# A change to a kernel

A Trainium2 kernel in raw Bass. Each change is traced through the code before it is run; then its result is given, and at the end why.

## The inputs

From the reference program:

~~~python
kernel_name = 'mk_adaln_d1_jaxref_r8_1b7f66'
_drawn_inputs = setup_inputs
def setup_inputs(seed: int=0):
    np.random.seed(seed)
    _w = jnp.asarray
    def _L0_attn_setup():
        import jax, jax.numpy as jnp
        import numpy as np
        B, T, C = (2, 256, 128)
        DIM, H = (128, 16)
        HD = DIM // H
        key = jax.random.key(seed)
        ks = jax.random.split(key, 6)
        s_in = 1.0 / np.sqrt(C)
        s_proj = 1.0 / np.sqrt(DIM)
        return {'x': jax.random.normal(ks[0], (B, T, C), dtype=jnp.float32), 'Wqkv': jax.random.normal(ks[1], (C, 3 * DIM), dtype=jnp.float32) * s_in, 'bqkv': jnp.zeros((3 * DIM,), dtype=jnp.float32), 'r_sigma': jnp.float32(0.1), 'Wproj': jax.random.normal(ks[2], (DIM, C), dtype=jnp.float32) * s_proj, 'bproj': jnp.zeros((C,), dtype=jnp.float32)}
    _L0_attn_in = _L0_attn_setup()
    def _L0_ffn_setup():
        import jax, jax.numpy as jnp
        import numpy as np
        B, T, D_IN, D_OUT = (4, 256, 128, 128)
        N_EXPERTS, N_ACTIVE = (8, 2)
        key = jax.random.key(seed)
        k1, k2, k3, k4, k5 = jax.random.split(key, 5)
        s_in = 1.0 / np.sqrt(D_IN)
        x = jax.random.normal(k1, (B, T, D_IN), dtype=jnp.float32)
        w_router = jax.random.uniform(k2, (N_EXPERTS, D_IN), jnp.float32, -s_in, s_in)
        b_router = jax.random.uniform(k3, (N_EXPERTS,), jnp.float32, -s_in, s_in)
        w_experts = jax.random.uniform(k4, (N_EXPERTS, D_OUT, D_IN), jnp.float32, -s_in, s_in)
        b_experts = jax.random.uniform(k5, (N_EXPERTS, D_OUT), jnp.float32, -s_in, s_in)
        return {'x': x, 'w_router': w_router, 'b_router': b_router, 'w_experts': w_experts, 'b_experts': b_experts}
    _L0_ffn_in = _L0_ffn_setup()
    _L0_c = _w((lambda *s: np.random.randn(*s).astype(np.float32) * 0.05)(16, 128))
    _L0_wmod = _w((lambda *s: np.random.randn(*s).astype(np.float32) * 0.05)(128, 6 * 128) * 128 ** (-0.5))
    _d = {'L0_attn_x': _L0_attn_in['x'], 'L0_attn_Wqkv': _L0_attn_in['Wqkv'], 'L0_attn_bqkv': _L0_attn_in['bqkv'], 'L0_attn_r_sigma': _L0_attn_in['r_sigma'], 'L0_attn_Wproj': _L0_attn_in['Wproj'], 'L0_attn_bproj': _L0_attn_in['bproj'], 'L0_ffn_w_router': _L0_ffn_in['w_router'], 'L0_ffn_b_router': _L0_ffn_in['b_router'], 'L0_ffn_w_experts': _L0_ffn_in['w_experts'], 'L0_ffn_b_experts': _L0_ffn_in['b_experts'], 'L0_c': _L0_c, 'L0_wmod': _L0_wmod}
    _x0 = _d['L0_attn_x']
    _d['L0_attn_x'] = jax.random.normal(jax.random.fold_in(jax.random.key(seed), 1), (16, 256, 128), dtype=_x0.dtype)
    del _x0
    return _d
def setup_inputs(seed=0):
    import zlib
    import numpy as np
    out = dict(_drawn_inputs(seed))
    spreads = {'L0_attn_bqkv': (0.0, 0.1), 'L0_attn_bproj': (0.0, 0.614)}
    factors = {'L0_ffn_b_experts': 8.0}
    for name, (base, spread) in spreads.items():
        noise = np.random.default_rng([zlib.crc32(name.encode()), seed]).standard_normal(out[name].shape)
        drawn = base * np.exp(spread * noise) if base else spread * noise
        out[name] = jnp.asarray(drawn.astype(out[name].dtype))
    for name, factor in factors.items():
        out[name] = (out[name] * factor).astype(out[name].dtype)
    return out
~~~

## The kernel

This version passes the check below. Parts that the changes do not touch are left out, as marked.

~~~python
from contextlib import ExitStack
import concourse.bass as bass
from concourse import mybir
F32 = mybir.dt.float32
F32R = mybir.dt.float32r
U32 = mybir.dt.uint32
ALU = mybir.AluOpType
ACT = mybir.ActivationFunctionType
AX = mybir.AxisListType
LN_EPS = 1e-5
GATE_MIN = 0.25
def adaln_block(nc, x, w_qkv, b_qkv, sigma, w_proj, b_proj, w_router, b_router, w_experts, b_experts, cond, w_mod, out):
    NB, T, C = x.shape
    P = 128
    NT = T // P
    NE = w_router.shape[0]
    HD = 8
    H = C // HD
    R = 4
# ... lines 20 to 22 left out
    NC = 4
    EC = NE // NC
    STEPS = NE * NT
# ... lines 26 to 30 left out
    with ExitStack() as ctx:
        def sb(name, shape, dt=F32):
            return ctx.enter_context(nc.sbuf_tensor(name, shape, dt))
        def sem(name):
            return ctx.enter_context(nc.semaphore(name))
        scores = ctx.enter_context(nc.psum_tensor("scores", [P, R, NT * T], F32))
        att_ps = ctx.enter_context(nc.psum_tensor("att_ps", [P, 512], F32))
        ffn_ps = ctx.enter_context(nc.psum_tensor("ffn_ps", [P, 512], F32))
        mid_ps = ctx.enter_context(nc.psum_tensor("mid_ps", [P, 512], F32))
        qkv_ps = ctx.enter_context(nc.psum_tensor("qkv_ps", [P, 512], F32))
        x_all = sb("x_all", [P, NB, NT * C])
        rb_all = sb("rb_all", [P, NB, 3 * C])
        ident = sb("ident", [P, P])
# ... lines 44 to 67 left out
        shift_col = sb("shift_col", [P, 2, NB])
# ... lines 69 to 82 left out
        xn = sb("xn", [P, 2, NT * C])
        h1 = sb("h1", [P, T])
        qkf = sb("qkf", [P, 2, T])
        sq = sb("sq", [P, 2, T])
        hl = sb("hl", [P, 4, T], F32R)
        norm_hi = sb("norm_hi", [P, T], F32R)
        norm_parts = sb("norm_parts", [P, T], F32R)
        st = sb("st", [P, 2, G, 2 * T], F32R)
        vpad = sb("vpad", [P, 2, NT, H, VH])
        probs = sb("probs", [P, G, R, NT * T])
        o_sb = sb("o_sb", [P, T])
        wg = sb("wg", [P, C])
        x2n = sb("x2n", [P, 2, NT * C])
        h2 = sb("h2", [P, T])
        h2_hi = sb("h2_hi", [P, 2, T], F32R)
        h2_lo = sb("h2_lo", [P, 2, T], F32R)
# ... lines 99 to 103 left out
        mask_t = sb("mask_t", [2 * NE, T], F32R)
# ... lines 105 to 136 left out
        vpad1_ok = sem("vpad1_ok")
# ... lines 138 to 165 left out
        h1_ok = sem("h1_ok")
# ... lines 167 to 175 left out
        v_ok = sem("v_ok")
# ... lines 177 to 181 left out
        o_ok = sem("o_ok")
# ... lines 183 to 185 left out
        x1_ok = sem("x1_ok")
# ... lines 187 to 193 left out
        h2_parts = sem("h2_parts")
# ... lines 195 to 197 left out
        logit_ok = sem("logit_ok")
        top_ok = sem("top_ok")
        topi_ok = sem("topi_ok")
        eq_ok = sem("eq_ok")
        mask_ok = sem("mask_ok")
        m_ps = sem("m_ps")
        m_sb = sem("m_sb")
        b_ps = sem("b_ps")
        acc_init = sem("acc_init")
        f_ps = sem("f_ps")
        acc_step = sem("acc_step")
        gated_ok = sem("gated_ok")
        res_ok = sem("res_ok")
        prod_ok = sem("prod_ok")
        sum_ok = sem("sum_ok")
        bias_sb_ok = sem("bias_sb_ok")
        bias_res = sem("bias_res")
        last_gated = sem("last_gated")
# ... lines 216 to 228 stand in the diff
            return mid_ps if b < NB - 1 else scores[:, 2, :]
        def b_bank(b):
            return mid_ps[:, 0:NT * C] if b < NB - 1 else scores[:, 2, 0:NT * C]
        def norm_tile(b):
            return (slice(0, NN), slice(0, T)) if b == 0 else (slice(0, P), slice(0, P))
        def stacked(b):
            return 16 * (7 * (b // 2 + 1) - (2 if b % 2 == 0 else 0))
        def steps(b, n):
            return STEPS * b + n - (STEPS // 2 if b == NB - 1 else 0)
        hl_f = hl[:, :, :].bitcast(F32)
        st_f = st[:, :, :, :].bitcast(F32)
        np_f = norm_parts[:, :].bitcast(F32)
        block = ctx.enter_context(nc.Block())
        @block.sync
        def _(sp):
# ... lines 244 to 256 left out
            def stack(b):
# ... lines 258 to 268 left out
                if b == 0:
                    sp.dma_start(st_f[11:P:16, par, :, T:2 * T], np_f[NN // 2:NN, :]).then_inc(done, 16)
                else:
                    for t in range(NT):
                        sp.dma_start(st_f[3:P:16, par, :, t * P:(t + 1) * P], np_f[2 * t * ROWS:(2 * t + 1) * ROWS, 0:P]).then_inc(done, 16)
                        sp.dma_start(st_f[11:P:16, par, :, T + t * P:T + (t + 1) * P],
# ... lines 275 to 295 left out
        def _(pool):
            nc.gpsimd.memset(ident[:, :], 0.0).then_inc(ident_z, 1)
            pool.wait_ge(ident_z, 1)
            nc.gpsimd.affine_select(out=ident[:, :], in_=ident[:, :], compare_op=ALU.not_equal, fill=1.0, base=0,
# ... lines 300 to 306 left out
            def preset(par, half):
                nc.gpsimd.tensor_copy(st[:, par, :, half * T:(half + 1) * T],
                                      ones_col[:, half:half + 1].unsqueeze(1).broadcast_to([P, G, T])).then_inc(st_ok[par], 1)
# ... lines 310 to 314 left out
            def normalise(b, par):
                pool.wait_ge(rstd1, b + 1)
                for t in range(NT):
                    i = nc.gpsimd.tensor_scalar(xn[:, par, t * C:(t + 1) * C], x_all[:, b, t * C:(t + 1) * C],
                                                stats[:, 0, par, 3 * t + 1:3 * t + 2], rstd[:, 0, t:t + 1], ALU.subtract, ALU.mult)
                i.then_inc(xn_ok, 1)
            def gate(b):
                par = b % 2
                pool.wait_ge(acc_step, STEPS * (b + 1))
# ... lines 324 to 337 left out
            def step(k):
                par = k % 2
                if has(k + 2) and k != 0:
# ... lines 341 to 343 left out
                    if k == -1:
                        normalise(k + 2, par)
# ... lines 346 to 357 left out
                if has(k + 2) and k >= 0:
                    normalise(k + 2, par)
# ... lines 360 to 363 left out
            def tail():
# ... lines 365 to 368 left out
                nc.gpsimd.tensor_tensor(h2_lo[:, b % 2, :], h2[:, :], h2_hi[:, b % 2, :].bitcast(F32), ALU.subtract).then_inc(h2_parts, 1)
                q = (b - 1) % 2
                pool.wait_ge(acc_step, steps(b - 1, STEPS // 2))
# ... lines 372 to 391 left out
        def _(act):
# ... lines 393 to 397 left out
            nc.scalar.activation(silu_t[:, 0, :], ffn_ps[:, 0:NB], ACT.Exp, scale=-1.0).then_inc(c_exp, 1)
# ... lines 399 to 409 left out
            def norm_high(b):
                act.wait_ge(n_ps, b + 1)
                nc.scalar.copy(norm_hi[norm_tile(b)], qkv_ps[norm_tile(b)]).then_inc(nh_ok, 1)
# ... lines 413 to 416 left out
            def first_norm_rows():
                act.wait_ge(norm_ok, 1)
                nc.scalar.dma_start(st_f[3:P:16, 0, :, 0:T], np_f[0:NN // 2, :]).then_inc(st_in[0], 16)
            def exp(k, g, half):
                n = G * k + g
                act.wait_ge((qk_a, qk_b)[half], n + 1)
                if k > 0:
                    act.wait_ge(pv_done, n - G + 1)
                nc.scalar.activation(probs[:, g, 2 * half:2 * half + 2, :], scores[:, 2 * half:2 * half + 2, :], ACT.Exp,
                                     scale=two_sigma).then_inc((exp_a, exp_b)[half], 1)
            def start_acc(b):
                act.wait_ge(b_ps, b + 1)
                if b >= 2:
                    act.wait_ge(gated_ok, b - 1)
                nc.scalar.copy(acc[:, b % 2, :, :].rearrange("p t c -> p (t c)"), b_bank(b)).then_inc(acc_init, 1)
            def heads_out(b):
                act.wait_ge(pv_done, G * (b + 1))
# ... lines 434 to 452 stand in the diff
                    nc.scalar.mul(sig[:, 1:2], sig[:, 0:1], 2.0).then_inc(sig_ok, 1)
                    first_low_rows()
                    first_norm_rows()
                    act.wait_ge(sig_ok, 1)
                    nc.scalar.reg_load(two_sigma, sig[0:1, 1:2].bitcast(U32))
                    act.wait_ge(ld_be, 32)
# ... lines 459 to 475 stand in the diff
                    exp(k, 3, 1)
                if has(k + 2):
# ... lines 478 to 485 stand in the diff
                mask_rows(b - 1)
                start_acc(b - 1)
                second_norm(b)
                act.wait_ge(h2_ok, NB)
                nc.scalar.copy(h2_hi[:, b % 2, :], h2[:, :]).then_inc(h2_hi_ok, 1)
                for c in (NC - 2, NC - 1):
                    act.wait_ge(f_ps, NC * (b - 1) + c + 1)
                    for e in range(EC):
                        for t in range(NT):
                            i = nc.scalar.mul(prod[:, EC * (c - NC // 2) + e, t, :], f_bank(b - 1, c)[:, (t * EC + e) * C:(t * EC + e + 1) * C],
                                              mask[:, (b - 1) % 2, t, 0, EC * c + e:EC * c + e + 1].bitcast(F32))
                        i.then_inc(prod_ok, 1)
                mask_rows(b)
                act.wait_ge(b_ps, b + 1)
                nc.scalar.copy(last_bias[:, :, :].rearrange("p t c -> p (t c)"), b_bank(b)).then_inc(bias_sb_ok, 1)
# ... lines 501 to 505 left out
        def _(dve):
            v = nc.vector
            def columns():
                v.tensor_reduce(ones_col[:, 0:1], ident[:, 11:P:16], AX.X, ALU.add)
                v.tensor_reduce(ones_col[:, 1:2], ident[:, 3:P:16], AX.X, ALU.add).then_inc(cols_ok, 1)
            def silu():
# ... lines 512 to 516 left out
                v.tensor_tensor(s_t[:, :], ffn_ps[:, 0:NB], silu_t[:, 1, :], ALU.mult).then_inc(c_silu, 1)
            def modulation(n):
                dve.wait_ge((mod_ps, mod2_ps)[n], 1)
                cols = mid_ps[:, 2 * n * NB:2 * (n + 1) * NB].rearrange("p (m b) -> p m b", m=2)
                done = (mod_sb, mod2_sb)[n]
                v.tensor_copy(shift_col[:, n, :], cols[:, 0, :]).then_inc(done, 1)
                v.tensor_scalar(scale_col[:, n, :], cols[:, 1, :], 1.0, float(C) ** 0.5, ALU.add, ALU.mult).then_inc(done, 1)
            def first_normalise():
                dve.wait_ge(rstd1, 1)
                for t in range(NT):
                    i = v.tensor_scalar(xn[:, 0, t * C:(t + 1) * C], x_all[:, 0, t * C:(t + 1) * C],
# ... lines 528 to 534 left out
            def bias_columns():
                dve.wait_ge(ld_bq, 16)
                for a in range(2):
                    i = v.tensor_tensor(bq_pick[:, a, :].rearrange("p (r g d) -> p r g d", r=R, g=G),
                                        ident[:, :].rearrange("p (r d g) -> p r g d", r=R, d=HD),
                                        bq_all[:, a * C:(a + 1) * C].rearrange("p (r g d) -> p r g d", r=R, g=G), ALU.mult)
                i.then_inc(bq_pick_ok, 1)
                v.tensor_reduce(nw_pick[:, :, :], ident[:, :].rearrange("p (r d g) -> p r g d", r=R, d=HD), AX.X, ALU.add).then_inc(nw_pick_ok, 1)
# ... lines 543 to 548 left out
                v.tensor_reduce(lo_col[:, :], ident[:, :].rearrange("p (m i g) -> p i m g", i=2, g=G)[:, 1, :, :], AX.XY, ALU.add, negate=True).then_inc(nw_ok, 1)
                v.tensor_reduce(be_col[:, :], ident[:, NE:2 * NE], AX.X, ALU.add, negate=True).then_inc(nw_ok, 1)
                v.tensor_copy(ident_r[:, :], ident[:, :]).then_inc(ident_r_ok, 1)
            def gate_rows():
                dve.wait_ge(gate_ps, 1)
                gates = scores[0:NB, 1, 0:2 * C].rearrange("b (m c) -> b m c", m=2)
# ... lines 555 to 565 left out
            def expert_weights(half):
                if half == 0:
                    dve.wait_ge(wet_ps, 1)
                    v.tensor_copy(wr_t[:, :], att_ps[:, 2 * C:2 * C + NE]).then_inc(wr_sb_ok, 1)
                    v.tensor_copy(we_t[:, 0:512], ffn_ps[:, :])
                else:
                    v.tensor_copy(we_t[:, 512:2 * 512], mid_ps[:, :]).then_inc(wet_sb, 1)
# ... lines 573 to 577 left out
            def experts(b, c):
                q = b % 2
                bank = f_bank(b, c)
                dve.wait_ge(f_ps, NC * b + c + 1)
                for e in range(EC):
                    for t in range(NT):
                        j = NT * (EC * c + e) + t
                        y = bank[:, (t * EC + e) * C:(t * EC + e + 1) * C]
                        m = mask[:, q, t, 0, EC * c + e:EC * c + e + 1].bitcast(F32)
                        if j < NT and b == NB - 1:
                            dve.wait_ge(gated_ok, b - 1)
                            dve.wait_ge(mask_ok, b + 1)
                            v.tensor_scalar(acc[:, q, t, :], y, m, None, ALU.mult).then_inc(acc_step, 1)
                            continue
                        if j < NT:
                            dve.wait_ge(acc_init, b + 1)
                        else:
                            dve.wait_ge(acc_step, steps(b, j - NT + 1))
                        v.scalar_tensor_tensor(acc[:, q, t, :], y, m, acc[:, q, t, :], ALU.mult, ALU.add).then_inc(acc_step, 1)
            def queries_keys(b):
# ... lines 598 to 600 left out
                v.tensor_tensor(qkf[:, :, :], qkv_ps[:, :].rearrange("p (a n) -> p a n", a=2),
                                bqk_col[:, :].unsqueeze(2).broadcast_to([P, 2, T]), ALU.add).then_inc(qkf_ok, 1)
            def norm_rows(b):
                dve.wait_ge(n_ps, b + 1)
                if b == 0:
                    v.tensor_copy(norm_hi[norm_tile(b)], qkv_ps[norm_tile(b)]).then_inc(nh_ok, 1)
                dve.wait_ge(nh_ok, b + 1)
                if b == 0:
                    dve.wait_ge(nw_ok, 3)
                tile = norm_tile(b)
                v.scalar_tensor_tensor(norm_parts[tile], norm_hi[tile].bitcast(F32), lo_col[tile[0], :], qkv_ps[tile],
                                       ALU.mult, ALU.add).then_inc(norm_ok, 1)
            def values(b):
                dve.wait_ge(v_ps, b + 1)
                if b == 1:
                    dve.wait_ge(vpad1_ok, 1)
                v.tensor_tensor(vpad[:, b % 2, :, :, 0:HD],
                                v_bank(b)[:, 0:NT * C].rearrange("p (t h d) -> p t h d", t=NT, d=HD),
                                bq_all[:, 2 * C:3 * C].rearrange("p (h d) -> p h d", d=HD).unsqueeze(1).broadcast_to([P, NT, H, HD]),
                                ALU.add).then_inc(v_ok, 1)
            def first_residual(b):
                dve.wait_ge(proj_ps, b + 1)
                dve.wait_ge(xp_ok, b + 1)
                v.tensor_tensor(x_all[:, b, :], p_bank(b)[:, 0:NT * C], x_all[:, b, :], ALU.add).then_inc(x1_ok, 1)
                dve.wait_ge(x1_ok, b + 1)
                ln_stats(1, b, b % 2, bn2)
            def normalise(b):
                par = b % 2
                dve.wait_ge(rstd2, b + 1)
                for t in range(NT):
                    i = v.tensor_scalar(x2n[:, par, t * C:(t + 1) * C], x_all[:, b, t * C:(t + 1) * C],
                                        stats[:, 1, par, 3 * t + 1:3 * t + 2], rstd[:, 1, t:t + 1], ALU.subtract, ALU.mult)
                i.then_inc(x2n_ok, 1)
            def split_h2(b):
                par = b % 2
                dve.wait_ge(h2_ok, b + 1)
                v.tensor_copy(h2_hi[:, par, :], h2[:, :]).then_inc(h2_hi_ok, 1)
                dve.wait_ge(h2_hi_ok, b + 1)
                v.tensor_tensor(h2_lo[:, par, :], h2[:, :], h2_hi[:, par, :].bitcast(F32), ALU.subtract).then_inc(h2_parts, 1)
            def choose(b):
                dve.wait_ge(r_ps, b + 1)
                if b == 0:
                    dve.wait_ge(ld_br, 16)
                    dve.wait_ge(slot_ok, 1)
                v.tensor_tensor(logit[:, :, :], mid_ps[:, 0:NT * NE].rearrange("p (t e) -> p t e", t=NT),
                                br_all[:, :].unsqueeze(1).broadcast_to([P, NT, NE]), ALU.add).then_inc(logit_ok, 1)
                dve.wait_ge(logit_ok, b + 1)
                for t in range(NT):
                    i = v.max(top[:, t, :], logit[:, t, :])
                i.then_inc(top_ok, 1)
                dve.wait_ge(top_ok, b + 1)
                for t in range(NT):
                    i = v.max_index(topi[:, t, :], top[:, t, :], logit[:, t, :])
                i.then_inc(topi_ok, 1)
                dve.wait_ge(topi_ok, b + 1)
                v.tensor_tensor(eq[:, :, :, :], slot_e[:, :, :, :], topi[:, :, 0:2].unsqueeze(3).broadcast_to([P, NT, 2, NE]),
                                ALU.is_equal).then_inc(eq_ok, 1)
                dve.wait_ge(eq_ok, b + 1)
                v.tensor_tensor(mask[:, b % 2, :, :, :], eq[:, :, 0:1, :].broadcast_to([P, NT, 2, NE]),
                                eq[:, :, 1:2, :].broadcast_to([P, NT, 2, NE]), ALU.add).then_inc(mask_ok, 1)
            def split_weights():
                dve.wait_ge(wet_sb, 1)
                v.tensor_copy(we_hi[:, :], we_t[:, :]).then_inc(we_hi_ok, 1)
# ... lines 664 to 671 stand in the diff
                    elif k >= 2:
                        dve.wait_ge(ld_xb[k % 2], 16 * (k // 2))
                    ln_stats(0, k + 2, k % 2, bn1)
                if k == -2:
                    silu()
                    first_normalise()
                    modulation(0)
                if k == -1:
                    bias_columns()
                if has(k + 1) and k != 0:
# ... lines 682 to 717 stand in the diff
                first_residual(b)
                experts(b - 1, 0)
                normalise(b)
                experts(b - 1, 1)
                choose(b)
                for c in range(NC):
                    experts(b, c)
                par = b % 2
                dve.wait_ge(acc_step, steps(b, STEPS))
                v.tensor_tensor(acc[:, par, :, :], acc[:, par, :, :], rb_all[:, b, 2 * C:3 * C].unsqueeze(1).broadcast_to([P, NT, C]),
                                ALU.mult).then_inc(last_gated, 1)
                dve.wait_ge(last_gated, 1)
                dve.wait_ge(bias_res, 1)
                v.tensor_tensor(x_all[:, b, :], x_all[:, b, :], acc[:, par, :, :].rearrange("p t c -> p (t c)"), ALU.add).then_inc(res_ok, 1)
            dve.wait_ge(ident_ok, 1)
# ... lines 733 to 738 left out
        def _(pe):
            def warm_up(n):
                for _ in range(n):
                    pe.matmul(scores[:, R - 1, 0:P], ident[:, :], ident[:, :], start=True, stop=True)
            def fill(n):
                pe.wait_ge(wr_sb_ok, 1)
                for _ in range(n):
                    pe.matmul(att_ps[:, 0:P], ident[:, :], ident[:, :], start=True, stop=True)
            def modulation():
                pe.wait_ge(ident_ok, 1)
                warm_up(3)
                pe.wait_ge(ld_c, 16)
                pe.transpose(ffn_ps[:, 0:NB], c_sb[:, :], ident[0:NB, 0:NB]).then_inc(ct_ps, 1)
                warm_up(4)
                pe.wait_ge(c_silu, 1)
                pe.wait_ge(ld_mod, 16)
                for m in range(2):
                    i = pe.matmul(mid_ps[:, m * NB:(m + 1) * NB], w_mod_sb[:, m * C:(m + 1) * C], s_t[:, :], start=True, stop=True)
                i.then_inc(mod_ps, 1)
            def more_modulation():
                pe.wait_ge(ld_gate, 16)
                pe.wait_ge(mod_sb, 2)
                for m in (3, 4):
                    i = pe.matmul(mid_ps[:, (m - 1) * NB:m * NB], w_mod_sb[:, m * C:(m + 1) * C], s_t[:, :], start=True, stop=True)
                i.then_inc(mod2_ps, 1)
                for j, m in enumerate((2, 5)):
                    i = pe.matmul(scores[0:NB, 1, j * C:(j + 1) * C], s_t[:, :], w_mod_sb[:, m * C:(m + 1) * C], start=True, stop=True)
                i.then_inc(gate_ps, 1)
            def expert_weights():
# ... lines 768 to 770 left out
                pe.wait_ge(v_ok, 1)
                for e in range(NE):
                    pe.transpose((ffn_ps, mid_ps)[e // 4][:, (e % 4) * C:(e % 4 + 1) * C], we_sb[:, e, :], ident[:, :])
                pe.transpose(att_ps[:, 2 * C:2 * C + NE], wr_sb[:, :], ident[0:NE, 0:NE]).then_inc(wet_ps, 1)
            def qk_scores(k, g):
                n = G * k + g
                par = k % 2
                if g == 0:
                    pe.wait_ge(st_in[par], stacked(k))
                if n > 0:
                    pe.wait_ge(exp_a, n)
                else:
                    pe.wait_ge(g_step, 4)
                for t in range(NT):
                    for r in range(R):
                        rows = slice(r * ROWS, (r + 1) * ROWS)
                        if t == 0 and r == 2 and n > 0:
                            pe.wait_ge(exp_b, n)
                        i = pe.matmul(scores[:, r, t * T:(t + 1) * T], st[rows, par, g, t * P:(t + 1) * P],
                                      st[rows, par, g, T:2 * T], start=True, stop=True)
                        if t == NT - 1 and r % 2 == 1:
                            i.then_inc((qk_a, qk_b)[r // 2], 1)
            def pv(b, g, halves=range(NT)):
                if 0 in halves:
                    pe.wait_ge(exp_a, G * b + g + 1)
                    pe.wait_ge(exp_b, G * b + g + 1)
                    if g == 0:
# ... lines 798 to 803 stand in the diff
                    for r in range(R):
                        heads = vpad[:, b % 2, t, r * G:(r + 1) * G, :].rearrange("p h w -> p (h w)")
                        i = pe.matmul(att_ps[r * ROWS:(r + 1) * ROWS, 0:T], heads[:, g * ROWS:(g + 1) * ROWS],
                                      probs[:, g, r, t * T:(t + 1) * T], start=(g == 0 and t == 0), stop=(g == G - 1 and t == NT - 1))
                if NT - 1 in halves:
                    i.then_inc(pv_done, 1)
            def strips(n=R):
# ... lines 811 to 816 stand in the diff
                    for m in strips():
                        i = pe.matmul(qkv_ps[m, a * T:(a + 1) * T], wqk_sb[:, a, m], h1[:, :], start=True, stop=True)
                i.then_inc(qk_ps, 1)
            def values(b):
                if b > 0:
                    pe.wait_ge(norm_ok, b + 1)
                for t in range(NT):
                    tokens = h1[:, t * P:(t + 1) * P]
                    for m in strips():
                        i = pe.matmul(v_bank(b)[m, t * C:(t + 1) * C], tokens[:, m], wqkv_sb[:, 2 * C:3 * C], start=True, stop=True)
                i.then_inc(v_ps, 1)
            def norms(b):
                pe.wait_ge(sq_ok, b + 1)
                if b == 0:
                    pe.wait_ge(nw_ok, 3)
                rows, tokens = norm_tile(b)
                n = tokens.stop
                for j in range(rows.stop // ROWS):
                    a, t = j % 2, j // 2
                    i = pe.matmul(qkv_ps[j * ROWS:(j + 1) * ROWS, tokens], nw[:, :, :, :].rearrange("p r i g -> p (r i g)"),
                                  sq[:, a, t * n:(t + 1) * n], start=True, stop=True)
# ... lines 838 to 848 stand in the diff
                pe.wait_ge(wg_ok, b + 1)
# ... lines 850 to 856 stand in the diff
                        i = pe.matmul(p_bank(b)[m, t * C:(t + 1) * C], tokens[:, m], wg[:, :], start=True, stop=True)
# ... lines 858 to 864 stand in the diff
                i.then_inc(x2t_ps, 1)
            def router(b):
                pe.wait_ge(h2_ok, b + 1)
                for t in range(NT):
                    tokens = h2[:, t * P:(t + 1) * P]
                    for m in strips(R if b < NB - 1 else 1):
                        i = pe.matmul(mid_ps[m, t * NE:(t + 1) * NE], tokens[:, m], wr_t[:, :], start=True, stop=True)
                i.then_inc(r_ps, 1)
            def turn_mask(b):
# ... lines 874 to 879 stand in the diff
                i.then_inc(m_ps, 1)
            def expert_bias(b):
                pe.wait_ge(m_sb, b + 1)
                if b == 0:
                    pe.wait_ge(be_ok, 1)
                for t in range(NT):
                    i = pe.matmul(b_bank(b)[:, t * C:(t + 1) * C], mask_t[:, t * P:(t + 1) * P], be_parts[:, :], start=True, stop=True)
                i.then_inc(b_ps, 1)
            def experts(b, c):
                if c == 0:
# ... lines 890 to 905 stand in the diff
                    es = slice(c * EC * C, (c + 1) * EC * C)
                    pe.matmul(dst, hi, we_hi[:, es], start=True, stop=False)
                    pe.matmul(dst, lo, we_hi[:, es], start=False, stop=False)
                    i = pe.matmul(dst, hi, we_lo[:, es], start=False, stop=True)
                i.then_inc(f_ps, 1)
            def start():
                qk_rows(0)
                values(0)
                norms(0)
                more_modulation()
                turn_x(1)
                expert_weights()
            def step(k):
# ... lines 919 to 975 stand in the diff
                experts(b - 1, 1)
                experts(b - 1, 2)
                turn_x2(b)
                experts(b - 1, 3)
                router(b)
                experts(b, 0)
                experts(b, 1)
                turn_mask(b)
                experts(b, 2)
                expert_bias(b)
                experts(b, 3)
            modulation()
            for k in range(-2, NB):
                step(k)
            tail()
# ... lines 991 to 1010 left out
~~~

## The check

Each version is built for the chip and then run in the instruction-level simulator with its race detector on. The run must end, and the outputs must be finite and agree with the reference within bounds. A version can fail by a data race, a semaphore race, a deadlock, NaN or inf, wrong values, a read of memory that it has not written, or a refusal by the build. The simulator fills memory that was never written with NaN and refuses most reads of bytes that still belong to an earlier tile.

## Change 1, to the kernel above

~~~diff
--- before.py
+++ after.py
@@ -216,13 +216,15 @@
         def has(b):
             return 0 <= b < NB
         def f_bank(b, c):
+            if b <= NB - 4:
+                return (qkv_ps, ffn_ps, att_ps if b < NB - 4 else qkv_ps, ffn_ps)[c][:, :]
             if b == NB - 3:
                 return (qkv_ps, ffn_ps)[c % 2][:, :]
             if b == NB - 2:
                 return (qkv_ps[:, :], scores[:, 0, :], scores[:, 1, :], scores[:, 3, :])[c]
-            if b == NB - 1:
-                return (ffn_ps[:, :], att_ps[:, :], qkv_ps[:, :], scores[:, 0, :])[c]
-            return ffn_ps[:, :]
+            return (ffn_ps[:, :], att_ps[:, :], qkv_ps[:, :], scores[:, 0, :])[c]
+        def x_bank(b):
+            return qkv_ps[:, 0:T] if b < 2 else mid_ps[:, T:2 * T]
         def v_bank(b):
             return qkv_ps if b > 0 else ffn_ps
         def p_bank(b):
@@ -434,19 +436,20 @@
                 nc.scalar.copy(o_sb[:, :], att_ps[:, 0:T]).then_inc(o_ok, 1)
             def second_norm(b):
                 act.wait_ge(x2t_ps, b + 1)
+                if b > 0:
+                    act.wait_ge(h2_parts, b)
                 nc.scalar.activation(h2[:, :], mid_ps[:, 0:T], ACT.Identity, bias=shift_col[:, 1, b:b + 1],
                                      scale=scale_col[:, 1, b:b + 1]).then_inc(h2_ok, 1)
             def mask_rows(b):
                 act.wait_ge(m_ps, b + 1)
                 nc.scalar.copy(mask_t[:, :], mid_ps[0:2 * NE, 0:T]).then_inc(m_sb, 1)
             def step(k):
+                last = k == NB - 1
                 if has(k):
                     exp(k, 0, 0)
                     exp(k, 0, 1)
                 if has(k - 1):
                     heads_out(k - 1)
-                if has(k - 2):
-                    mask_rows(k - 2)
                 if k == -1:
                     high_parts(0)
                     act.wait_ge(ld_sig, 16)
@@ -459,17 +462,21 @@
                     nc.scalar.copy(be_hi[:, :], be_sb[:, :]).then_inc(be_hi_ok, 1)
                 if has(k + 1) and k >= 0:
                     high_parts(k + 1)
-                if has(k - 2):
-                    start_acc(k - 2)
                 if has(k):
                     exp(k, 1, 0)
                     exp(k, 1, 1)
                 if has(k + 1) and k >= 0:
                     norm_high(k + 1)
+                if has(k - 2):
+                    mask_rows(k - 2)
+                if last:
+                    start_acc(k - 2)
                 if has(k):
                     exp(k, 2, 0)
                     exp(k, 2, 1)
-                if has(k - 1):
+                if has(k - 2) and not last:
+                    start_acc(k - 2)
+                if last:
                     second_norm(k - 1)
                 if has(k):
                     exp(k, 3, 0)
@@ -478,8 +485,10 @@
                     act.wait_ge(xt_ps, k + 3)
                     if k == -2:
                         act.wait_ge(mod_sb, 2)
-                    nc.scalar.activation(h1[:, :], qkv_ps[:, 0:T], ACT.Identity, bias=shift_col[:, 0, k + 2:k + 3],
+                    nc.scalar.activation(h1[:, :], x_bank(k + 2), ACT.Identity, bias=shift_col[:, 0, k + 2:k + 3],
                                          scale=scale_col[:, 0, k + 2:k + 3]).then_inc(h1_ok, 1)
+                if has(k - 1) and not last:
+                    second_norm(k - 1)
             def tail():
                 b = NB - 1
                 heads_out(b)
@@ -664,8 +673,9 @@
                 dve.wait_ge(we_hi_ok, 1)
                 v.tensor_tensor(we_lo[:, :], we_t[:, :], we_hi[:, :].bitcast(F32), ALU.subtract).then_inc(we_ok, 1)
             def step(k):
+                last = k == NB - 1
                 if has(k - 3):
-                    experts(k - 3, 2)
+                    experts(k - 3, 1)
                 if has(k + 2):
                     if k <= 0:
                         dve.wait_ge((ld_x, ld_x0, ld_x1)[k + 2], 16)
@@ -682,36 +692,41 @@
                     queries_keys(k + 1)
                 if k == -1:
                     first_parts()
-                if has(k - 3):
-                    experts(k - 3, 3)
-                if k == -1:
                     norm_rows(0)
-                if k == NB - 1:
-                    experts(k - 2, 0)
-                if has(k - 1):
-                    first_residual(k - 1)
-                if has(k + 1) and k >= 0:
-                    norm_rows(k + 1)
-                if has(k - 2):
-                    experts(k - 2, 0 if k < NB - 1 else 1)
-                if has(k - 1):
-                    normalise(k - 1)
-                if has(k + 1):
-                    values(k + 1)
-                if k == -1:
+                    values(0)
                     modulation(1)
                     gate_rows()
                     expert_weights(0)
                     queries_keys(1)
                     expert_weights(1)
+                    return
+                if k == -2:
+                    return
+                if has(k - 2):
+                    choose(k - 2)
+                if has(k - 1):
+                    first_residual(k - 1)
+                if has(k - 3):
+                    experts(k - 3, 2)
+                if has(k + 1):
+                    norm_rows(k + 1)
+                if has(k - 1):
+                    normalise(k - 1)
+                if has(k - 2):
+                    split_h2(k - 2)
+                if has(k - 3):
+                    experts(k - 3, 3)
+                if has(k + 1):
+                    values(k + 1)
                 if k == 0:
                     split_weights()
                 if has(k - 2):
-                    experts(k - 2, 1 if k < NB - 1 else 2)
-                if has(k - 1):
+                    experts(k - 2, 0)
+                if last:
+                    experts(k - 2, 1)
                     split_h2(k - 1)
-                if has(k - 1):
                     choose(k - 1)
+                    experts(k - 2, 2)
             def tail():
                 b = NB - 1
                 experts(b - 2, 3)
@@ -798,6 +813,8 @@
                         pe.wait_ge(v_ok, b + 1)
                         if b > 0:
                             pe.wait_ge(o_ok, b)
+                            if 3 <= b < NB - 1:
+                                pe.wait_ge(acc_step, STEPS * (b - 3) + 3 * EC * NT)
                         else:
                             pe.wait_ge(wr_sb_ok, 1)
                 for t in halves:
@@ -811,6 +828,8 @@
                 return [slice(j * (P // n), (j + 1) * (P // n)) for j in range(n)]
             def qk_rows(b):
                 pe.wait_ge(h1_ok, b + 1)
+                if b >= 4:
+                    pe.wait_ge(acc_step, STEPS * (b - 4) + EC * NT)
                 if b == 0:
                     pe.wait_ge(wqk_ok, 1)
                 for a in range(2):
@@ -838,11 +857,13 @@
                 i.then_inc(n_ps, 1)
             def turn_x(b):
                 pe.wait_ge(xn_ok, b + 1)
-                if b > 0:
+                if b == 1:
                     pe.wait_ge(v_ok, b)
                     pe.wait_ge(norm_ok, b)
-                for t in range(NT):
-                    i = pe.transpose(qkv_ps[:, t * P:(t + 1) * P], xn[:, b % 2, t * C:(t + 1) * C], ident[:, :])
+                elif b > 3:
+                    pe.wait_ge(acc_init, b - 3)
+                for t in range(NT):
+                    i = pe.transpose(x_bank(b)[:, t * P:(t + 1) * P], xn[:, b % 2, t * C:(t + 1) * C], ident[:, :])
                 i.then_inc(xt_ps, 1)
             def project(b):
                 pe.wait_ge(o_ok, b + 1)
@@ -850,7 +871,7 @@
                 if b == 0:
                     pe.wait_ge(wet_sb, 1)
                 elif b < NB - 1:
-                    pe.wait_ge(acc_init, b)
+                    pe.wait_ge(logit_ok, b)
                 for t in range(NT):
                     tokens = o_sb[:, t * P:(t + 1) * P]
                     for m in strips():
@@ -858,7 +879,7 @@
                 i.then_inc(proj_ps, 1)
             def turn_x2(b):
                 pe.wait_ge(x2n_ok, b + 1)
-                if b == NB - 1:
+                if b > 0:
                     pe.wait_ge(acc_init, b)
                 for t in range(NT):
                     i = pe.transpose(mid_ps[:, t * P:(t + 1) * P], x2n[:, b % 2, t * C:(t + 1) * C], ident[:, :])
@@ -874,6 +895,8 @@
                 if b == 0:
                     pe.wait_ge(ident_r_ok, 1)
                 pe.wait_ge(mask_ok, b + 1)
+                if b < NB - 2:
+                    pe.wait_ge(x1_ok, b + 2)
                 for t in range(NT):
                     i = pe.transpose(mid_ps[0:2 * NE, t * P:(t + 1) * P].bitcast(F32R),
                                      mask[:, b % 2, t, :, :].rearrange("p a e -> p (a e)"), ident_r[:, :])
@@ -890,16 +913,19 @@
                     pe.wait_ge(h2_parts, b + 1)
                     if b == 0:
                         pe.wait_ge(we_ok, 1)
-                if b == NB - 3 and c == 0:
-                    pe.wait_ge(v_ok, NB)
-                elif b == NB - 3:
-                    pe.wait_ge(acc_step, steps(b, (c - 1) * EC * NT))
+                if b <= NB - 4 and c == 0:
+                    pe.wait_ge(v_ok, b + 4)
+                elif b <= NB - 4 and c == 2 and b < NB - 4:
+                    pe.wait_ge(o_ok, b + 3)
+                elif b <= NB - 4 and c == 1:
+                    if b > 0:
+                        pe.wait_ge(acc_step, steps(b, 0))
+                elif b <= NB - 3:
+                    pe.wait_ge(acc_step, steps(b, 0 if c == 0 else (c - 1) * EC * NT) if c < 2 else steps(b, (c - 1) * EC * NT))
                 elif b == NB - 2 and c == 0:
                     pe.wait_ge(acc_step, steps(b - 1, 3 * EC * NT))
                 elif b == NB - 1 and c != 1:
                     pe.wait_ge(acc_step, (steps(b - 2, STEPS), 0, steps(b - 1, EC * NT), steps(b - 1, 2 * EC * NT))[c])
-                elif b < NB - 2 and NC * b + c > 0:
-                    pe.wait_ge(acc_step, EC * NT * (NC * b + c))
                 for t in range(NT):
                     dst = f_bank(b, c)[:, t * EC * C:(t + 1) * EC * C]
                     hi, lo = h2_hi[:, b % 2, t * P:(t + 1) * P], h2_lo[:, b % 2, t * P:(t + 1) * P]
@@ -919,57 +945,65 @@
                 if k == -1:
                     start()
                     return
-                if has(k):
-                    qk_scores(k, 0)
+                if k == -2:
+                    turn_x(0)
+                    warm_up(1)
+                    return
+                last = k == NB - 1
+                qk_scores(k, 0)
+                if has(k - 1):
+                    pv(k - 1, 2, (1,))
+                if has(k + 1):
+                    qk_rows(k + 1)
                 if has(k - 1):
                     pv(k - 1, 3)
-                if has(k + 1) and k >= 0:
-                    qk_rows(k + 1)
-                if k == 0:
-                    fill(4)
+                if has(k - 2):
+                    router(k - 2)
+                qk_scores(k, 1)
+                if has(k - 1):
+                    project(k - 1)
+                if has(k + 1):
+                    norms(k + 1)
+                if last:
+                    pv(k, 0)
+                if has(k - 3):
+                    experts(k - 3, 2)
+                    experts(k - 3, 3)
                 if has(k - 2):
                     turn_mask(k - 2)
-                if has(k - 3):
-                    experts(k - 3, 3)
+                if last:
+                    expert_bias(k - 2)
+                qk_scores(k, 2)
+                if not last:
+                    pv(k, 0)
+                if has(k + 1):
+                    values(k + 1)
+                pv(k, 1)
+                if last:
+                    experts(k - 2, 0)
+                    turn_x2(k - 1)
+                if has(k - 2) and not last:
+                    expert_bias(k - 2)
+                qk_scores(k, 3)
+                if last:
+                    pv(k, 2)
+                    experts(k - 2, 1)
+                    router(k - 1)
+                    experts(k - 2, 2)
+                    return
+                pv(k, 2, (0,))
                 if has(k - 2):
-                    expert_bias(k - 2)
-                if k == NB - 1:
                     experts(k - 2, 0)
-                if has(k):
-                    qk_scores(k, 1)
-                    pv(k, 0, (0,))
-                if has(k - 1):
-                    project(k - 1)
-                if has(k + 1) and k >= 0:
-                    norms(k + 1)
-                if has(k - 2):
-                    experts(k - 2, 0 if k < NB - 1 else 1)
-                if has(k):
-                    qk_scores(k, 2)
-                    pv(k, 0, (1,))
-                    pv(k, 1, (0,))
-                if has(k + 1) and k >= 0:
-                    values(k + 1)
-                if has(k - 2):
-                    experts(k - 2, 1 if k < NB - 1 else 2)
+                    experts(k - 2, 1)
                 if has(k - 1):
                     turn_x2(k - 1)
-                if has(k):
-                    qk_scores(k, 3)
-                    pv(k, 1, (1,))
-                    pv(k, 2)
-                if has(k - 1):
-                    router(k - 1)
                 if has(k + 2):
                     turn_x(k + 2)
-                if k == -2:
-                    warm_up(1)
-                if has(k - 2):
-                    experts(k - 2, 2 if k < NB - 1 else 3)
             def tail():
                 b = NB - 1
                 pv(b, 3)
                 project(b)
+                experts(b - 2, 3)
                 turn_mask(b - 1)
                 expert_bias(b - 1)
                 experts(b - 1, 0)
~~~

### Trace

1. The hunks, in the diff's order.
- `f_bank`: for b<=12 the banks become qkv, ffn, att (qkv at b=12), ffn. New `x_bank`: qkv for b<2, else `mid_ps[:, T:2*T]`.
- ACT: `second_norm` gains a wait on `h2_parts`; `mask_rows`, `start_acc` and `second_norm` move; h1 reads `x_bank`.
- DVE: `step` is reordered, with returns at k=-2 and -1; `choose` and `split_h2` run a step later.
- `pv`: new `acc_step` wait for `att_ps`. `qk_rows`: new `acc_step` wait for b>=4.
- `turn_x`: the `v_ok`/`norm_ok` waits now hold for b==1 only; b>3 waits `acc_init`; the destination is `x_bank`.
- `project` waits `logit_ok`; `turn_x2` waits `acc_init` for b>0; `turn_mask` waits `x1_ok`; the waits of PE `experts` are rewritten.
- PE `step` and `tail` are reordered; `fill(4)` is removed.
Constants: NB=16, T=256, STEPS=16, EC*NT=4, and four groups g.

2. Does `mid_ps` stay ordered in a middle step k? PE writes it by router(k-2), project(k-1), turn_mask(k-2), expert_bias(k-2), turn_x2(k-1), turn_x(k+2).
- Router waits `h2_ok`, so second_norm(k-2) has read.
- Project waits `logit_ok` k-1, so choose(k-2) has read.
- turn_mask waits `x1_ok` k, so first_residual(k-1) has read.
- expert_bias waits `m_sb` k-1; turn_x2 waits `acc_init` k-1.
- turn_x(k+2) follows on PE.
ACT issues h1(k+2), which waits for turn_x's `xt_ps`, before second_norm(k-1), so neither reads the bank while turn_x writes it. This closes for k>=2.

3. First trips of the same bank. turn_x(2) at k=0 overwrites the expert transposes. It waits `xn_ok` 3, which follows DVE's ln_stats(2), queued after `expert_weights(1)` has copied `mid_ps`. turn_x(3) at k=1 follows turn_x2(0), whose `x2n_ok` comes after first_residual(0). Closed.

4. Does `att_ps` clash? experts(k-3,2) waits `o_ok` b+3 = k, which heads_out(k-1) raises. pv(k,0) then waits `acc_step` 16(k-3)+12, after DVE has read experts(k-3,2). At k=15 that block is b=12 and uses qkv, so the exclusion `b < NB - 1` is right. Closed.

5. Does `ffn_ps` clash? experts(b,1) waits 16b, so (b-1,3) has been read. experts(b,3) falls to `steps(b, 8)`, so (b,1) has been read. For b=0, `we_ok` follows DVE's copy out of ffn. Closed.

6. Deadlock in a middle step? DVE choose(k-2) needs router(k-2), early on PE. first_residual(k-1) needs project(k-1), ahead of experts(k-3,2) and (k-3,3). pv(k,0) needs DVE experts(k-3,2), whose matmuls precede it. experts(k-2,0) needs values(k+1) and split_h2(k-2), both reachable. ACT's mask_rows needs only turn_mask, which precedes qk_scores(k,2). No cycle appears in the printed lines. Pool's placement of `gate` is left out.

7. Last step, k=15. expert_bias(13) precedes qk_scores(15,2), and start_acc(13) precedes exp(15,2). experts(13,0) waits 208, which DVE experts(12,3) reaches. turn_x2(14) waits `acc_init` 14. In the tail experts(13,3) waits 216. ACT's tail write of `h2_hi[:,1]` follows `x2t_ps` 16, which is after that matmul in PE order. `f_ps` stays in order b, c. Closed.

8. Do h2 and the masks survive? second_norm(k-1) waits `h2_parts` k-1, so split_h2(k-2) has read h2; router(k-2) precedes turn_x2(k-1) on PE, so it has read too. choose(k-2) reuses the mask slot of block k-4, finished in DVE step k-1. Closed.

9. Is `qkv_ps` ordered between blocks? Before, turn_x(b) wrote qkv and waited `v_ok` b and `norm_ok` b, so qk_rows(b) inherited both. Now turn_x(b) for b>=2 writes `mid_ps` and carries neither wait, while qk_rows(b) still writes `qkv_ps[m, a * T:(a + 1) * T]`, over the bytes that DVE values(b-1) reads through `v_bank(b-1) = qkv_ps`.
For b>=4 the new wait `STEPS * (b - 4) + EC * NT` requires experts(b-4,0), and PE issued that after `v_ok` b. At b=4 this is `acc_step` 4, and experts(0,0) waited `v_ok` 4. Closed from there on.

10. What closes b=2? PE values(1) runs in step 0 and raises `v_ps` 2; DVE values(1) then reads qkv and raises `v_ok` 2. PE next runs pv(0,1), qk_scores(0,3), pv(0,2,(0,)), turn_x(2); in step 1 qk_scores(1,0), pv(0,2,(1,)), qk_rows(2).
- turn_x(2) waits `xn_ok` 3: pool normalise(2), from ln_stats(2), which DVE issues before values(1).
- qk_rows(2) waits `h1_ok` 3: ACT's h1(2), from `xt_ps` 3.
- qk_scores(1,0) waits `st_in[1]`, the stacking of rows whose last visible source is norm_rows(1), also before values(1) on DVE.
- pv(0,0) waited only `v_ok` 1. The first wait for `v_ok` 2 is pv(1,0), later in step 1 than qk_rows(2).
No printed line orders the DVE read before the PE write.

11. b=3: PE values(2) is in step 1; qk_rows(3) in step 2 waits `h1_ok` 4. Before it, turn_x2(0) waits `x2n_ok` 1, from normalise(0), which precedes values(2) on DVE, and `v_ok` has been awaited only to 2. `v_ok` 3 is awaited at pv(2,0), later. The same gap. The Trainium skill's PSUM page says a TensorE write and a VectorE access to one bank and quadrant at once raise a collision and are not arbitrated, so timing is no guard. Parts of pool's and sync's steps are left out; nothing printed puts a `v_ok` wait there.

12. Weighing: bank rotation, tail and deadlock checks close on the printed waits. The fault left is qk_rows(2) and qk_rows(3) writing `qkv_ps` while DVE values(1) and values(2) may still read it, since `v_ok` was dropped from turn_x and the replacement starts at b=4. The forecast is a data race flagged in the early blocks; the remaining doubt is an ordering through unprinted pool or sync lines.

Verdict before the run: it fails with a data race (chance of passing: 21 in 100).

### Result

The version failed with a data race.

~~~text
PsumBankConflict: PSUM bank conflict (core 0): PE WRITE(qkv_ps) and the earlier DVE READ(qkv_ps) both use PSUM bank 7, partitions 0-31, and nothing orders them: the earlier instruction is DVE instruction #44 and engine PE is only synchronized with DVE instructions through #43.
Prior Instruction I-1434 : DVE TensorTensor wait:S[vpad1_ok]>=1 out=[dt.float32@vpad_set+1280:[[2560, 128], [40, 32], [1, 8]]] in=[dt.float32@qkv_ps_set:[[512, 128], [1, 256]], dt.float32@bq_all_set+256:[[384, 128], [0, 2], [1, 128]]] op=AluOpType.add  update:S[v_ok]++1
Current Instruction I-2685 :  PE Matmult wait:S[h1_ok]>=3 out=[dt.float32@qkv_ps_set:[[512, 32], [1, 256]]] in=[dt.float32@h1_set:[[256, 128], [1, 256]], dt.float32@wqk_sb_set:[[256, 128], [1, 32]]] start_tensor_calc=True stop_tensor_calc=True tile_size=(128, 32) tile_position=(0, 0) 
~~~

## Trying a fix

Steps 10 and 11 found this. DVE #44 is the `values(1)` add that reads `qkv_ps` and raises `v_ok`; the PE matmul waiting `h1_ok` 3 is the first of `qk_rows(2)`. PE is synchronised only through #43. Both `qk_rows(2)` and `qk_rows(3)` need `v_ok` b.

~~~diff
--- before.py
+++ after.py
@@ -831,4 +831,6 @@
                 if b >= 4:
                     pe.wait_ge(acc_step, STEPS * (b - 4) + EC * NT)
+                elif b > 1:
+                    pe.wait_ge(v_ok, b)
                 if b == 0:
                     pe.wait_ge(wqk_ok, 1)
~~~

The wait puts the reads of `values(1)` and `values(2)`, and the `norm_rows` reads queued before them, ahead of the two writes. Block 1 is covered by `turn_x(1)`, and later blocks by `acc_step`. PE has already issued the matmuls that those DVE instructions need, so no cycle appears. The main risk is a second fault in left-out Pool or sync lines, such as a circular wait through `xp_ok` or `gate`; the printed checks otherwise close. Chance of passing: 82 in 100.

The patched version passed the check.

The run confirms that, with `v_ok` awaited for blocks 2 and 3, the check finds no fault; the patched version was not run on a chip. It also settles the forecast's doubt over left-out Pool and sync lines for the simulated program. The patch cures the fault. It gives up running `qk_rows(2)` and `qk_rows(3)` beside the `qkv_ps` reads of `values(1)` and `values(2)`; the bank rotation stays. The wait for block 3 was not tested alone.

## Why change 1 failed

The deciding rule is the check's: two engines that use one PSUM bank on the same partitions must be ordered. Before the change `turn_x(2)` and `turn_x(3)` ran ahead of `qk_rows(2)` and `qk_rows(3)` in PE order, so their `v_ok` waits protected those writes too.

A run on the chip can be harmed: the Trainium skill's PSUM page says such overlap is not arbitrated, raises an error and gives colliding readers mostly wrong data. Whether the two would overlap in time was not run.

The trace in hindsight. The forecast was right. Steps 9 and 10 decided it, and they hold.

Step 11's second case, `qk_rows(3)` against `values(2)`, is likely but was not shown by a run, since the check stopped at the first; the patched version orders it with `v_ok` 3. Steps 10 and 11 left open an ordering through unprinted Pool or sync lines; the result settles that none exists for b=2. Step 6 also rested partly on left-out Pool lines; the patched version, which differs by one added wait, ran to its end.

To carry over. When an instruction is moved to another PSUM bank and its waits are dropped, list the later accesses to the old bank that relied on those waits. Check the replacement wait for every trip, the first ones included.
